# A change to a kernel

A Trainium2 kernel in raw Bass. Each change is traced through the code before it is run; then its result is given, and at the end why.

## The inputs

From the reference program:

~~~python
kernel_name = 'mk_conv_preact_d2_conv_nchw384_r2_e15f68'
~~~

The reference program's inputs, by name, type and shape:

~~~text
x: float32 [16, 192, 32, 32]
L0_conv_in_proj_w: float32 [844, 192]
L0_conv_conv_w: float32 [448, 1, 3, 3]
L0_conv_conv_b: float32 [448]
L0_conv_dt_bias: float32 [12]
L0_conv_A_log: float32 [12]
L0_conv_D: float32 [12]
L0_conv_norm_w: float32 [384]
L0_conv_norm_b: float32 [384]
L0_conv_out_proj_w: float32 [192, 384]
L1_conv_W_proj: float32 [416, 192]
L1_conv_b_proj: float32 [416]
L1_conv_A_log: float32 [192, 16]
L1_conv_D: float32 [192]
L1_conv_dt_bias: float32 [192]
L1_conv_W_out: float32 [192, 192]
L1_conv_b_out: float32 [192]
~~~

## The kernel

This version passes the check below. Parts that the changes do not touch are left out, as marked.

~~~python
from contextlib import ExitStack
import concourse.bass as bass
from concourse import mybir
ALU = mybir.AluOpType
ACT = mybir.ActivationFunctionType
F32 = mybir.dt.float32
BF16 = mybir.dt.bfloat16
AX_X = mybir.AxisListType.X
P = 128
B, C, H, W = 16, 192, 32, 32
L = H * W
Q = 128
NCH = L // Q
CB_ = C - P
GROUP = 6
GEPS = 1e-5
LEPS = 1e-5
DI = 384
NS = 32
NH = 12
HD = 32
XM = DI // P
CONVD = DI + 2 * NS
PROJ0 = 2 * DI + 2 * NS + NH
ZD = DI + NH
HPB = 4
NRB = NH // HPB
MASKED = -1e30
S1 = 16
PROJ1 = 2 * C + 2 * S1
BLK = 32
SG = P // BLK
NG = S1 // SG
NB = C // BLK
WB = P // BLK
HALF = L // 2
# ... lines 37 to 43 stand in the diff
CONV_ORDER = (0, 3, 1, 2)
CONV_AT = (3, 5, 7, 10)
IM_AT = (2, 3, 4, 7)
IM_FILLS = (2, 6, 4, 9)
CONV_BANKS = ((6, 7), (4, 5), (6, 7), (4, 5))
BC_CONV = 1
PW = W + 1
TAPW = 6
IML = (H + 2) * PW + 1
IMB = (H // 2 + 2) * PW + 1
STAGE = IML + 2
BSTAGE = IMB + 2
SSD_AT = 13
SSD_LAST = 9
# ... lines 58 to 64 stand in the diff
PIECE = (0, 2)
MID = 1
P1_TILES = (("dA", 0), ("BC", 0), ("xA", 0), ("xdB", 0), ("xdB", 1), ("dA", 1), ("xA", 1), ("BC", 1))
K_BC, K_XA, K_MID, K_D2, K_X2 = 2, 3, 5, 6, 7
K_ALL = len(P1_TILES)
BC_STORE_AT, MID_STORE_AT, LAST_STORE_AT = 5, 6, 8
OUT_AT = 19
SLOTS_DU, DRING, WRING, HRING, CRING = 4, 3, 2, 3, 6
LEAD = 3
BATCH = 2
BATCHES = UNITS // BATCH
HALF_BATCHES = HU // BATCH
WIDE = NG * WB
WIDE_BATCHES = WIDE // BATCH
def unit(i):
    p = i % HU
    if p < WIDE:
        return p // WB, p % WB
    return (p - WIDE) // (NB - WB), WB + (p - WIDE) % (NB - WB)
def last_of_group(i0, g):
# ... lines 85 to 94 stand in the diff
FIRST_USE = [min(i for i in range(UNITS) if block_load(i) == j) for j in range(LOADS)]
LAST_USE = [max(i for i in range(UNITS) if block_load(i) == j) for j in range(LOADS)]
class Signal:
    def __init__(self, sem, per_image):
        self.sem, self.per_image = sem, per_image
    def at(self, n, k):
        return n * self.per_image + k
class Steps:
    def __init__(self, eng, raised, n):
        self.eng, self.raised, self.n, self.done = eng, raised, n, 0
    def __call__(self, ins):
        self.done += 1
        ins.then_inc(self.raised.sem, 1)
        self.eng.wait_ge(self.raised.sem, self.raised.at(self.n, self.done))
def build(nc, scratch, x_d, inw_d, cw_d, cb_d, dtb_d, alog0_d, d0_d, nw_d, nb_d, outw_d,
          wp_d, bp_d, alog1_d, d1_d, dtb1_d, wo_d, bo_d, out_d):
    with ExitStack() as ctx:
        def sb(name, shape, dt=F32):
            return ctx.enter_context(nc.sbuf_tensor(name, shape, dt))
        def sem(name):
            return ctx.enter_context(nc.semaphore(name))
        def sig(name, per_image):
            return Signal(sem(name), per_image)
        bank = [ctx.enter_context(nc.psum_tensor(f"bank{i}", [P, 512], F32)) for i in range(8)]
        B_GATE, B_OUT, B_YSUM = 0, 1, 2
        B_XY, B_CBT, B_STATE = 3, 4, 5
        B_LAST = ((6, 7), (0, 1))
        FILL_BANKS = (3, 4, 5)
        B_CSUM = 3
        ROW_BANKS = (6, 6, 7)
        P1_BANKS = (3, 4, 5, 6, 7, 3, 5, 6)
        ident = sb("ident", [P, P])
# ... lines 127 to 189 left out
        at = [0]
# ... lines 191 to 199 left out
        im = [ssd[:, o:o + 2 * IML].rearrange("p (k d) -> p k d", d=IML) for o in (6 * HALF, 0)]
        imb = ssd[:, 6 * HALF + 2 * IML:6 * HALF + 2 * IML + 2 * IMB].rearrange("p (k d) -> p k d", d=IMB)
        x1a = [sb(f"x1a{p}", [P, L]) for p in range(2)]
        x1b = [sb(f"x1b{p}", [CB_, L]) for p in range(2)]
        xcm = sb("xcm", [P, 3, HALF])
        bcrep = sb("bcrep", [P, NG, 2, HALF])
        delta = sb("delta", [P, 3, HALF])
        u1 = sb("u1", [P, 3, HALF])
        durep = sb("durep", [P, SLOTS_DU, 2, HALF])
        dec = sb("dec", [P, DRING, HALF])
        def decay_of(i):
            return dec[:, DECAY_HOME[i] - 8, :] if DECAY_HOME[i] >= 8 else bank[DECAY_HOME[i]][:, :]
        wr = sb("wr", [P, WRING, HALF])
        bcm = ssd[0:2 * S1, 12 * HALF:14 * HALF].rearrange("p (h t) -> p h t", h=2)
        kept = scratch.rearrange("a w c l -> a (w c l)").rearrange("a (h c k t) -> a h c k t", h=2, c=C, k=2)
        bc_d = nc.dram_tensor("bc_rows", (2, S1, 2, HALF), F32, kind="Internal").ap()
        hst = sb("hst", [P, HRING, HALF])
        carry = sb("carry", [P, HU])
        hc = sb("hc", [P, CRING, HALF])
        cwr = hc[:, 0, 0:8 * 9].rearrange("p (b t) -> p b t", t=9)
        eye = hc[:, 1, 0:BLK]
        y1a = sb("y1a", [P, HALF])
        y1b = sb("y1b", [P, HALF])
        attv = ssd[:, 0:2 * NH * Q]
        sp_e = attv[:, 0:3 * HALF].rearrange("p (c d) -> p c d", d=HALF)
        sp_l = attv[:, 3 * HALF:6 * HALF].rearrange("p (c d) -> p c d", d=HALF)
# ... lines 226 to 258 left out
        row_ps = sig("row_ps", NCH * NRB)
        row_exp = sig("row_exp", NCH * NRB)
# ... lines 261 to 292 left out
        w_made = sig("w_made", UNITS)
        decay_ready = sig("decay_ready", UNITS)
        scanned = sig("scanned", UNITS)
        carried = sig("carried", HU)
        hc_ready = sig("hc_ready", UNITS)
        y_sum_ps = sig("y_sum_ps", BATCHES)
        y1_copied = sig("y1_copied", 4)
        x1_ps = sig("x1_ps", 4)
        o1_ps = sig("o1_ps", 4)
# ... lines 302 to 362 left out
        def _(sp):
# ... lines 364 to 410 left out
            assert n[0] == NLOADS, n
# ... lines 412 to 422 left out
            def read_block(j, par):
                hf, k = divmod(j, NB)
                src = kept[par, hf, k * BLK:(k + 1) * BLK, :, :].rearrange("d k t -> d (k t)").unsqueeze(1)
                dst = durep[:, j % SLOTS_DU, :, :].rearrange("p k t -> p (k t)")
                sp.dma_start(dst, bc(src, [BLK, SG, 2 * HALF])).then_inc(du_read[j % SLOTS_DU].sem, 16)
            def read_rows(hf, g):
                src = bc_d[hf, SG * g:SG * (g + 1), :, :].rearrange("n w t -> n (w t)").unsqueeze(0)
                dst = bcrep[:, g, :, :].rearrange("p w t -> p (w t)")
                sp.dma_start(dst, bc(src, [BLK, SG, 2 * HALF])).then_inc(bc_read[g].sem, 16)
            def reads(b, s, par, prev):
                if s == 0:
                    sp.wait_ge(kept_first.sem, kept_first.at(b, 16 * 2))
                    read_block(0, par)
                    read_block(1, par)
                    sp.wait_ge(kept_bc.sem, kept_bc.at(b, 16 * 2))
                    read_rows(0, 0)
                if s == 1:
                    if prev:
                        sp.wait_ge(scanned.sem, scanned.at(b - 1, LAST_USE[LOADS - 2] + 1))
                    read_block(2, par)
                    read_rows(0, 1)
                if s == 2:
                    if prev:
                        sp.wait_ge(scanned.sem, scanned.at(b - 1, LAST_USE[LOADS - 1] + 1))
                    read_block(3, par)
                    if prev:
                        sp.wait_ge(hc_ready.sem, hc_ready.at(b - 1, last_of_group(HU, 2) + 1))
                    read_rows(0, 2)
                if s == 3:
                    if prev:
                        sp.wait_ge(hc_ready.sem, hc_ready.at(b - 1, last_of_group(HU, 3) + 1))
                    read_rows(0, 3)
                for j in range(SLOTS_DU, LOADS):
                    free = LAST_USE[j - SLOTS_DU]
                    if s == free + LEAD:
                        sp.wait_ge(scanned.sem, scanned.at(b, free + 1))
                        read_block(j, par)
                for g in range(NG):
                    free = last_of_group(0, g)
                    if s == free + LEAD + 1:
                        sp.wait_ge(hc_ready.sem, hc_ready.at(b, free + 1))
                        read_rows(1, g)
            def shifted_copies(n, u, scan):
                m = CONV_ORDER[u]
                sp.wait_ge(fill_copied.sem, fill_copied.at(n, IM_FILLS[u]))
                if m == 1 and scan:
                    sp.wait_ge(delta_ready.sem, delta_ready.at(n - 1, 3))
                if m == 2:
                    sp.wait_ge(conv_ps.sem, conv_ps.at(n, 1))
                src, dst, w, slot = (stage[m % 2], im[m % 2], IML, m % 2) if m < XM else (bcst, imb, IMB, 2)
                for q in range(2):
                    for x in range(2):
                        for k in range(2):
# ... lines 476 to 482 stand in the diff
                        sp.dma_start(out_d[b - 1, P:C, :], x1b[1 - par][:, :]).then_inc(stored.sem, 16)
                    if scan:
                        for at, piece, kept in ((MID_STORE_AT, MID, kept_mid), (LAST_STORE_AT, 2, kept_second)):
                            if s == at:
                                sp.wait_ge(delta_ready.sem, delta_ready.at(b, piece + 1))
                                keep(par, 0, delta, piece, kept)
                                sp.wait_ge(u1_later.sem, u1_later.at(b, piece))
                                keep(par, 1, u1, piece, kept)
# ... lines 491 to 497 stand in the diff
                    if first:
                        for u, at in enumerate(IM_AT):
                            if s == at:
                                shifted_copies(b + 1, u, scan)
                if first:
                    sp.wait_ge(u1_first.sem, u1_first.at(b + 1, 1))
                    keep(1 - par, 1, u1, 0, kept_first)
                    if scan:
                        sp.wait_ge(hc_ready.sem, hc_ready.at(b, last_of_group(HU, 0) + 1))
                    keep(1 - par, 0, delta, 0, kept_first)
                    sp.wait_ge(p1_copied.sem, p1_copied.at(b + 1, K_BC))
                    keep_rows(0)
            traffic(-1, 1, False, False, True, True)
            traffic(0, 0, True, False, True, True)
            with sp.Fori(0, (B - 4) // 2) as i:
                traffic(2 * i + 1, 1, True, True, True, True)
                traffic(2 * i + 2, 0, True, True, True, True)
            traffic(B - 3, 1, True, True, True, True)
            traffic(B - 2, 0, True, True, True, False)
            traffic(B - 1, 1, True, True, False, False)
            traffic(B, 0, False, True, False, False)
            sp.wait_ge(stored.sem, B * 32)
        @block.gpsimd
        def _(pool):
            done = [0]
            def made_before(ins):
                done[0] += 1
                ins.then_inc(s_pool, 1)
                pool.wait_ge(s_pool, done[0])
            made_before(nc.gpsimd.memset(wt1b[CB_:P, :], 0.0))
            made_before(nc.gpsimd.memset(wt0b[CB_:P, :], 0.0))
            made_before(nc.gpsimd.memset(xnb[CB_:P, :], 0.0))
# ... lines 530 to 558 left out
            nc.gpsimd.memset(carry[:, :], 0.0).then_inc(s_const, 1)
# ... lines 560 to 588 left out
                nc.gpsimd.tensor_tensor(lrs[:, c % 2:c % 2 + 1], lve[:, c % 2:c % 2 + 1], neghalf[:, 0:1],
                                        ALU.pow).then_inc(lrs_ready.sem, 1)
            def first_block(n, s):
                c = chunk_at(s, 1)
                if c >= 0:
                    if c < NCH - 1:
                        scaled_x(n, c)
                    else:
                        pool.wait_ge(xt_copied.sem, xt_copied.at(n, NCH))
                c = chunk_at(s, 2)
                if c >= 0:
                    plus_dx(n, c)
                c = chunk_at(s, 4)
                if c >= 0:
                    layer_rstd(n, c)
                if s == PRE_AT + 3:
                    group_rstd(n, 1)
            def second_half(n, s, par):
                for piece in (MID, 2):
                    if s == piece + 1:
                        pool.wait_ge(delta_ready.sem, delta_ready.at(n, piece + 1))
                        pool.wait_ge(p1_copied.sem, p1_copied.at(n, (K_MID, K_X2)[piece - 1]))
                        nc.gpsimd.tensor_tensor(u1[:, piece, :], delta[:, piece, :], xcm[:, piece, :], ALU.mult).then_inc(u1_later.sem, 1)
            def states_by_c(n, i, prev):
                hf, (g, k) = i // HU, unit(i)
                pool.wait_ge(scanned.sem, scanned.at(n, i + 1))
                if k == 0:
                    pool.wait_ge(bc_read[g].sem, bc_read[g].at(n, 16 * (hf + 1)))
                if i == last_of_group(0, 0):
                    pool.wait_ge(kept_bc.sem, kept_bc.at(n, 16 * 4))
                if i >= CRING or prev:
                    pool.wait_ge(y_sum_ps.sem, y_sum_ps.at(n, (i - CRING) // BATCH + 1))
# ... lines 621 to 632 stand in the diff
                        first_block(b + 1, s)
                    if more and s == EARLY_AT + 4:
                        group_rstd(b + 2, 0)
            group_rstd(0, 0)
            passes(pool, run)
        @block.scalar
        def _(act):
            nc.scalar.preload_act_table_set(EXP_LN)
            act.wait_ge(s_const, 2)
            for j, (_, n, kn, outs) in enumerate(jobs):
                act.wait_ge(s_wps, j + 1)
                for dst, s, w in outs:
                    src = bank[j % 8][0:kn, s:s + w]
                    nc.scalar.copy(dst, src).then_inc(s_wev, 1)
            act.wait_ge(s_wload, 16 * NLOADS)
            nc.scalar.activation(aneg0[:, :], aneg0[:, :], ACT.Exp).then_inc(s_wev, 1)
            nc.scalar.activation(aneg1[:, :], aneg1[:, :], ACT.Exp).then_inc(s_wev, 1)
            act.wait_ge(s_prep, PREPS)
            def staged(t, r0):
                return t[:, r0 * PW + 1:r0 * PW + 1 + 16 * PW].rearrange("p (r w) -> p r w", w=PW)[:, :, 0:W]
            def copy_conv(n, u):
                m = CONV_ORDER[u]
                act.wait_ge(conv_ps.sem, conv_ps.at(n, u + 1))
                for h in range(2):
                    t = slice(h * HALF, (h + 1) * HALF)
                    for q in range(2):
                        if m < XM:
                            r, r0 = slice(q * 64, q * 64 + 64), slice(h * 64, h * 64 + 64)
                            bias = cb if q == h else cbx
                            ins = nc.scalar.activation(xs[m][r, t], bank[CONV_BANKS[u][q]][r0, :], ACT.Silu, bias=bias[r0, m:m + 1])
                        else:
                            r = slice(64 * h + NS * q, 64 * h + NS * (q + 1))
# ... lines 665 to 668 left out
            def copy_fill(n, k):
                ps = bank[FILL_BANKS[k % 3]]
                act.wait_ge(fill_ps.sem, fill_ps.at(n, k + 1))
                if k == 6:
                    ins = nc.scalar.copy(dtx[:, :, :].rearrange("p c h -> p (c h)"), ps[:, 0:NCH * NH])
                elif k == 4:
                    ins = nc.scalar.copy(staged(bcst, 1), ps[:, :].rearrange("p (r w) -> p r w", w=W))
                elif k == 5:
                    r = 17 * PW + 1
                    nc.scalar.copy(bcst[0:64, r:r + W], ps[0:64, 0:W])
                    ins = nc.scalar.copy(bcst[64:P, 1:W + 1], ps[64:P, 0:W])
                else:
# ... lines 681 to 683 left out
                    ins = nc.scalar.copy(staged(stage[m % 2], 1 + 16 * h), ps[:, :].rearrange("p (r w) -> p r w", w=W))
                ins.then_inc(fill_copied.sem, 1)
            def exp_rows(n, c, r):
                act.wait_ge(row_ps.sem, row_ps.at(n, NRB * c + r + 1))
# ... lines 688 to 695 left out
                ins.then_inc(row_exp.sem, 1)
            def first_block(n, s, step, par, last, again):
# ... lines 698 to 730 left out
                if c >= 0:
# ... lines 732 to 737 left out
                    nc.scalar.copy(xtok[:, c % 2, :], bank[B_XY][:, :]).then_inc(xt_copied.sem, 1)
# ... lines 739 to 743 left out
            def copy_projected(n, k, last):
                act.wait_ge(p1_ps.sem, p1_ps.at(n, k + 1))
                if k == 0 and last:
                    act.wait_ge(kept_mid.sem, kept_mid.at(n - 1, 16 * 4))
                    act.wait_ge(kept_second.sem, kept_second.at(n - 1, 16 * 2))
                what, h = P1_TILES[k]
                ps = bank[P1_BANKS[k]]
                if what == "xdB":
                    rows_h = slice(h * CB_, (h + 1) * CB_)
                    nc.scalar.copy(xcm[rows_h, MID, :], ps[0:CB_, :])
                    nc.scalar.copy(delta[rows_h, MID, :], ps[CB_:P, :]).then_inc(p1_copied.sem, 1)
                elif what == "BC":
                    nc.scalar.copy(bcm[:, h, :], ps[0:2 * S1, :]).then_inc(p1_copied.sem, 1)
                else:
                    dst = {"dA": delta, "xA": xcm}[what][:, PIECE[h], :]
                    nc.scalar.copy(dst, ps[:, :]).then_inc(p1_copied.sem, 1)
            def softplus_parts(n, h, step):
                cc = slice(h, h + 1)
                act.wait_ge(p1_copied.sem, p1_copied.at(n, (1, K_MID, K_D2)[h]))
                act.wait_ge(y_ps.sem, y_ps.at(n, NCH))
                step(nc.scalar.activation(sp_e[:, cc, :], delta[:, cc, :], ACT.Abs))
                nc.scalar.activation(sp_e[:, cc, :], sp_e[:, cc, :], ACT.Exp, scale=-1.0).then_inc(spe_ready.sem, 1)
                act.wait_ge(spe_ready.sem, spe_ready.at(n, h + 1))
                nc.scalar.activation(sp_l[:, cc, :], sp_e[:, cc, :], ACT.Ln, bias=1.0).then_inc(spl_ready.sem, 1)
            def second_half(n, s, par, step):
                if s == 0:
                    softplus_parts(n, MID, step)
                if s == 1:
                    softplus_parts(n, 2, step)
            def decay(n, i, prev, first):
                (g, k), j = unit(i), block_load(i)
                if i == FIRST_USE[j]:
                    read = du_read[j % SLOTS_DU]
                    act.wait_ge(read.sem, read.at(n, 16 * (j // SLOTS_DU + 1)))
# ... lines 778 to 792 stand in the diff
                r = slice(hf * CB_, (hf + 1) * CB_)
                act.wait_ge(y_sum_ps.sem, y_sum_ps.at(n, HALF_BATCHES * (hf + 1)))
                nc.scalar.copy(y1b[r, :], bank[B_YSUM][r, :]).then_inc(y1_copied.sem, 1)
            def finish(n, s, h, par):
                j = s - END_AT[h]
                t = slice(h * HALF, (h + 1) * HALF)
                if j == 1:
                    act.wait_ge(o1_ps.sem, o1_ps.at(n, 2 * h + 1))
                    nc.scalar.activation(x1a[par][:, t], bank[B_LAST[h][0]][:, :], ACT.Identity,
                                         bias=boc[:, 0:1]).then_inc(out_ready.sem, 1)
                if j == 3:
                    act.wait_ge(o1_ps.sem, o1_ps.at(n, 2 * h + 2))
                    nc.scalar.activation(x1b[par][:, t], bank[B_LAST[h][1]][0:CB_, :], ACT.Identity,
                                         bias=boc[0:CB_, 1:2]).then_inc(out_ready.sem, 1)
# ... lines 807 to 828 stand in the diff
                        finish(b - 1, s, 1, 1 - par)
                    if scan:
                        finish(b, s, 0, par)
                assert not first or step.done == ACT_STEPS, step.done
            passes(act, run)
        @block.vector
        def _(dve):
            dve.wait_ge(s_const, 2)
            nc.vector.tensor_reduce(sel[:, :], ident[:, :].rearrange("p (c n) -> p c n", n=SG), AX_X, ALU.add).then_inc(s_prep, 1)
            nc.vector.tensor_reduce(eye, ident[:, :].rearrange("p (g c) -> p c g", c=BLK), AX_X, ALU.add).then_inc(s_prep, 1)
            dve.wait_ge(s_wload, 16 * NLOADS)
            dve.wait_ge(s_prep, 2)
            wv = wcv[:, :, :].rearrange("p (f b) c -> p f b c", f=2)
            taps = [BLK, 24, BLK]
            for r in range(4):
                rows = slice(r * BLK, (r + 1) * BLK)
                for off, tap in ((0, r % 2), (1, 2)):
                    if off == 0 or r % 2:
                        w = cwr[rows, :, :].rearrange("p b t -> p (b t)")[:, tap::3]
                        nc.vector.tensor_tensor(wv[rows, off, :, :], bc(eye[rows, :].unsqueeze(1), taps),
                                                bc(w.unsqueeze(2), taps), ALU.mult).then_inc(s_prep, 1)
            dve.wait_ge(s_wev, copies[-1] + 2)
            nc.vector.tensor_scalar(diag1a[:, :], ident[:, :], d1c[:, 0:1], None, ALU.mult).then_inc(s_prep, 1)
            nc.vector.tensor_scalar(diag1b[:, :], ident[:, :], d1c[:, 1:2], None, ALU.mult).then_inc(s_prep, 1)
            nc.vector.tensor_scalar(aneg0[:, :], aneg0[:, :], -1.0, None, ALU.mult).then_inc(s_prep, 1)
            nc.vector.tensor_scalar(aneg1[:, :], aneg1[:, :], -1.0, None, ALU.mult).then_inc(s_prep, 1)
            dve.wait_ge(s_prep, PREPS)
            def channel_stats(t, k, n, h):
                return nc.vector.bn_stats(st[0:n, k, h, :], t[:, h * HALF:(h + 1) * HALF])
            def channel_moments():
                nc.vector.memset(spare[:, :], 0.0)
                nc.vector.bn_aggr(mv[:, 0, :], st[:, 0, :, :].rearrange("p a s -> p (a s)")).then_inc(stats_ready.sem, 1)
                nc.vector.bn_aggr(mv[0:CB_, 1, :], st[0:CB_, 1, :, :].rearrange("p a s -> p (a s)")).then_inc(stats_ready.sem, 1)
# ... lines 862 to 908 left out
            def attention(n, c):
                dve.wait_ge(row_exp.sem, row_exp.at(n, NRB * (c + 1)))
# ... lines 911 to 1002 left out
                d = delta[:, cc, :]
                softplus(d, sp_e[:, cc, :], sp_l[:, cc, :], u1[:, cc, :], d, step).then_inc(delta_ready.sem, 1)
            def inputs(n, i, prev):
                hf, (g, k), j = i // HU, unit(i), block_load(i)
                if i == FIRST_USE[j]:
                    read = du_read[j % SLOTS_DU]
                    dve.wait_ge(read.sem, read.at(n, 16 * (j // SLOTS_DU + 1)))
                if k == 0:
                    dve.wait_ge(bc_read[g].sem, bc_read[g].at(n, 16 * (hf + 1)))
                for free, store, kept_all in ((LAST_USE[0], kept_mid, 16 * 4), (LAST_USE[2], kept_second, 16 * 2)):
                    if i == free:
                        dve.wait_ge(store.sem, store.at(n, kept_all))
                if i >= WRING or prev:
                    dve.wait_ge(scanned.sem, scanned.at(n, i - WRING + 1))
                nc.vector.tensor_tensor(wr[:, i % WRING, :], durep[:, j % SLOTS_DU, 1, :], bcrep[:, g, 0, :],
                                        ALU.mult).then_inc(w_made.sem, 1)
            def scan_unit(n, i, prev):
                hf, g = i // HU, i % HU
                dve.wait_ge(decay_ready.sem, decay_ready.at(n, i + 1))
                dve.wait_ge(w_made.sem, w_made.at(n, i + 1))
                if i >= HRING or prev:
                    dve.wait_ge(hc_ready.sem, hc_ready.at(n, i - HRING + 1))
                    if HRING <= i < HU + HRING:
                        dve.wait_ge(carried.sem, carried.at(n, i - HRING + 1))
                if hf:
                    dve.wait_ge(carried.sem, carried.at(n, g + 1))
                nc.vector.tensor_tensor_scan(hst[:, i % HRING, :], decay_of(i), wr[:, i % WRING, :],
                                             carry[:, g:g + 1] if hf else 0.0, ALU.mult, ALU.add).then_inc(scanned.sem, 1)
            early = Steps(dve, dve_early_steps, 0)
            loaded_stats(0, early)
            group_deviation(0, 0, early)
            group_variance(0, 0)
            def run(b, par, scan, end, first, more):
# ... lines 1036 to 1051 stand in the diff
                    if first:
                        first_block_later(b + 1, s, step, 1 - par, end)
                    if more and s == EARLY_AT:
                        loaded_stats(b + 2, early)
                    if more and s == EARLY_AT + 2:
                        group_deviation(b + 2, 0, early)
                    if more and s == EARLY_AT + 3:
                        group_variance(b + 2, 0)
                assert not first or step.done == DVE_STEPS, step.done
            passes(dve, run)
        @block.tensor
        def _(pe):
            pe.wait_ge(s_const, 2)
            pe.wait_ge(s_wload, 16 * NLOADS)
            for j, (src, n, kn, outs) in enumerate(jobs):
                if j >= 8:
                    pe.wait_ge(s_wev, copies[j - 8])
                nc.tensor.transpose(bank[j % 8][0:kn, 0:n], src, ident[0:n, 0:n]).then_inc(s_wps, 1)
            pe.wait_ge(s_prep, PREPS)
            pe.wait_ge(s_wev, copies[-1])
            def mm(out, lhsT, rhs, start, stop):
                return nc.tensor.matmul(out, lhsT, rhs, start=start, stop=stop, skip_group_check=True)
            def group_sum(out, stats):
                for m in range(2):
                    mm(out[:, m:m + 1], ga[:, m * P:(m + 1) * P], stats[0], True, False)
                    ins = mm(out[:, m:m + 1], gb[:, m * P:(m + 1) * P], stats[1], False, True)
                return ins
            def group_means(n, g):
                pe.wait_ge(stats_ready.sem, stats_ready.at(n, 2 * g + 2))
                group_sum(bank[4 - g][:, 0:2], (mv[:, 0, 0:1], mv[:, 1, 0:1])).then_inc(gmean_ps.sem, 1)
            def group_variances(n, g):
                pe.wait_ge(gdev_ready.sem, gdev_ready.at(n, g + 1))
                group_sum(bank[4][:, 2:4], (gq[:, 0:1], gq[:, 1:2])).then_inc(gvar_ps.sem, 1)
            def fill(n, k):
# ... lines 1086 to 1096 left out
                elif k in (4, 5):
                    w0 = ZD + DI
                    for h, (t0, w) in enumerate(((0, HALF), (HALF, HALF)) if k == 4 else ((HALF, W), (HALF - W, W))):
# ... lines 1100 to 1102 left out
                else:
                    m, h = FILL_TILES[k]
                    w0 = ZD + m * P
                    t = slice(h * HALF, (h + 1) * HALF)
# ... lines 1107 to 1111 left out
            def conv(n, u):
# ... lines 1113 to 1116 left out
                elif u >= 2:
# ... lines 1118 to 1120 left out
                for y in range(3):
                    for off in range(2):
                        for h in range(2):
                            for q in range(2):
                                for k in range(2):
# ... lines 1126 to 1129 left out
                                    elif h == 0:
# ... lines 1131 to 1208 left out
            def first_block(n, s, again):
# ... lines 1210 to 1224 left out
                if c >= 0:
# ... lines 1226 to 1228 left out
                    if c >= 1:
                        pe.wait_ge(row_exp.sem, row_exp.at(n, NRB * c - 1))
# ... lines 1231 to 1239 left out
                if c >= 0:
                    if c >= 1:
                        from_state(n, c)
                    pe.wait_ge(row_exp.sem, row_exp.at(n, NRB * c + 1))
# ... lines 1244 to 1247 left out
                if c >= 0:
                    if c >= 1:
                        pe.wait_ge(row_exp.sem, row_exp.at(n, NRB * c))
# ... lines 1251 to 1264 left out
            def project(n, k):
# ... lines 1266 to 1268 left out
                t = slice(h * HALF, (h + 1) * HALF)
                mm(o[0:w, :], wt1a[:, c0:c0 + w], xna[:, t], True, False)
                mm(o[0:w, :], wt1b[:, c0:c0 + w], xnb[:, t], False, True).then_inc(p1_ps.sem, 1)
            def start_rest(n, hf):
                r = slice(hf * CB_, (hf + 1) * CB_)
                pe.wait_ge(y1_copied.sem, y1_copied.at(n, 2 * hf + 1))
                pe.wait_ge(p1_copied.sem, p1_copied.at(n, K_MID))
                mm(bank[B_YSUM][r, :], diag1b[:, r], xcm[:, MID, :], True, False)
            def sum_states(n, k, prev):
                hf, kk = k // HALF_BATCHES, k % HALF_BATCHES
                if kk == 0:
                    if hf or prev:
                        pe.wait_ge(y1_copied.sem, y1_copied.at(n, 2 * hf))
                    pe.wait_ge(p1_copied.sem, p1_copied.at(n, (K_XA, K_X2)[hf]))
                    mm(bank[B_YSUM][:, :], diag1a[:, :], xcm[:, PIECE[hf], :], True, False)
                pe.wait_ge(hc_ready.sem, hc_ready.at(n, BATCH * (k + 1)))
                for i in range(BATCH * k, BATCH * (k + 1)):
                    g, blk = unit(i)
                    r0 = BLK * blk if blk < WB else hf * CB_ + BLK * (blk - WB)
                    ins = mm(bank[B_YSUM][r0:r0 + BLK, :], sel[:, :], hc[:, i % CRING, :], False, g == NG - 1)
                ins.then_inc(y_sum_ps.sem, 1)
            def finish(n, s, h, par):
                j = s - END_AT[h]
                if not 0 <= j < END_STEPS:
                    return
                r = slice(h * CB_, (h + 1) * CB_)
                t = slice(h * HALF, (h + 1) * HALF)
                m, late = divmod(j, 2)
                w, x1 = (P, CB_)[m], (x1a, x1b)[m]
                c = slice(m * P, m * P + w)
                o = bank[B_LAST[h][m]][0:w, :]
                if not late:
                    mm(o, ident[0:w, 0:w], x1[par][:, t], True, False).then_inc(x1_ps.sem, 1)
                else:
                    pe.wait_ge(x1_ps.sem, x1_ps.at(n, 2 * h + m + 1))
# ... lines 1304 to 1322 stand in the diff
                        if s == SSD_AT + 5:
                            pe.wait_ge(out_ready.sem, out_ready.at(b - 1, 4))
# ... lines 1325 to 1332 stand in the diff
                        finish(b, s, 0, par)
                    if more and s == EARLY_AT + 1:
                        pe.wait_ge(p1_copied.sem, p1_copied.at(b + 1, 2))
                        group_means(b + 2, 0)
                    if more and s == EARLY_AT + 2:
                        group_variances(b + 2, 0)
            group_means(0, 0)
            group_variances(0, 0)
            passes(pe, run)
EXP_LN = "natural_log_exp_and_others"
NLOADS = 65
PREPS = 12
DVE_STEPS = 35
DVE_EARLY_STEPS = 4
ACT_STEPS = 2
DVE_MID_STEPS = 6
ACT_MID_STEPS = 2
FILL_TILES = {0: (0, 0), 1: (0, 1), 2: (1, 0), 3: (1, 1), 7: (2, 0), 8: (2, 1)}
TINY = 1.1754944e-38
_INS = [("x", (B, C, L)), ("L0_conv_in_proj_w", (PROJ0, C)), ("L0_conv_conv_w", (CONVD, 9)),
        ("L0_conv_conv_b", (CONVD,)), ("L0_conv_dt_bias", (NH,)), ("L0_conv_A_log", (NH,)),
        ("L0_conv_D", (NH,)), ("L0_conv_norm_w", (DI,)), ("L0_conv_norm_b", (DI,)),
        ("L0_conv_out_proj_w", (C, DI)), ("L1_conv_W_proj", (PROJ1, C)), ("L1_conv_b_proj", (PROJ1,)),
        ("L1_conv_A_log", (C, S1)), ("L1_conv_D", (C,)), ("L1_conv_dt_bias", (C,)),
        ("L1_conv_W_out", (C, C)), ("L1_conv_b_out", (C,))]
def kernel(**inputs):
    import numpy as _np
    import concourse.bacc as _bacc
    from concourse import mybir as _mybir
    from concourse.bass_utils import run_bass_kernel_spmd as _run
    nc = _bacc.Bacc("TRN2", target_bir_lowering=False, num_devices=1)
    arrays, args = {}, []
    for name, shape in _INS:
        a = _np.ascontiguousarray(inputs[name]).reshape(shape)
# ... lines 1367 to 1373 left out
~~~

## The check

Each version is built for the chip and then run in the instruction-level simulator with its race detector on. The run must end, and the outputs must be finite and agree with the reference within bounds. A version can fail by a data race, a semaphore race, a deadlock, NaN or inf, wrong values, a read of memory that it has not written, or a refusal by the build. The simulator fills memory that was never written with NaN and refuses most reads of bytes that still belong to an earlier tile.

## Change 1, to the kernel above

~~~diff
--- before.py
+++ after.py
@@ -37,7 +37,10 @@
 CPH = HALF // Q
 HU = NG * NB
 UNITS = 2 * HU
-SLOTS = UNITS
+STEPS = 48
+UNITS_IN_STEP = [1, 1, 1, 1, 3, 1, 2, 1, 2, 1, 1, 2] + 28 * [1] + [0, 1, 0, 1, 0, 0, 1, 0]
+assert len(UNITS_IN_STEP) == STEPS and sum(UNITS_IN_STEP) == UNITS
+UNITS_AT = [range(sum(UNITS_IN_STEP[:s]), sum(UNITS_IN_STEP[:s + 1])) for s in range(STEPS)]
 FILLS = 9
 FILL_AT = (0, 0, 1, 1, 1, 1, 2, 2, 2)
 FILL_COPY_AT = (0, 0, 1, 1, 2, 2, 2, 3, 3)
@@ -58,7 +61,7 @@
 PRE_AT = SSD_AT + 2 * (NCH - 1) + SSD_LAST
 P1_AT = (4, 4, 5, 7, 7, 8, 9, 10)
 EARLY_AT = 41
-END_AT = (38, 10)
+END_AT = (31, 10)
 END_STEPS = 4
 COL_DB, COL_D, COL_BC = C, 2 * P, 2 * C
 WCOLS = 2 * C + 2 * S1
@@ -85,10 +88,11 @@
     return i0 + WIDE + (NB - WB) * (g + 1) - 1
 def block_load(i):
     return i // HU * NB + unit(i)[1]
+FRONT_UNITS, LAST_UNITS = 10, 42
 def decay_bank(i):
-    if i < 8 or i >= 38:
+    if i < FRONT_UNITS or i >= LAST_UNITS:
         return i % 2
-    return 6 + i % 2 if 31 <= i < 36 else None
+    return None
 DECAY_HOME = [i % DRING + 8 if decay_bank(i) is None else decay_bank(i) for i in range(UNITS)]
 DECAY_BEFORE = [max((j for j in range(i - UNITS, i) if DECAY_HOME[j % UNITS] == DECAY_HOME[i])) for i in range(UNITS)]
 LOADS = 2 * NB
@@ -476,7 +480,7 @@
                             r, r0 = (2 * q + x) * BLK, (2 * q + k) * BLK
                             sp.dma_start(dst[r:r + BLK, k, :], src[r0:r0 + BLK, x:x + w]).then_inc(im_landed[slot].sem, 16)
             def traffic(b, par, scan, end, first, load_next):
-                for s in range(SLOTS):
+                for s in range(STEPS):
                     if end and s == OUT_AT:
                         sp.wait_ge(out_ready.sem, out_ready.at(b - 1, 4))
                         sp.dma_start(out_d[b - 1, 0:P, :], x1a[1 - par][:, :]).then_inc(stored.sem, 16)
@@ -491,7 +495,8 @@
                         if s == BC_STORE_AT:
                             sp.wait_ge(p1_copied.sem, p1_copied.at(b, K_ALL))
                             keep_rows(1)
-                        reads(b, s, par, end)
+                        for i in UNITS_AT[s]:
+                            reads(b, i, par, end)
                     if load_next and s == PRE_AT + 2:
                         sp.wait_ge(x1_ready.sem, x1_ready.at(b + 1, 2 * NCH))
                         load_x(b + 2)
@@ -621,12 +626,13 @@
                 nc.gpsimd.tensor_tensor(hc[:, i % CRING, :], hst[:, i % HRING, :], bcrep[:, g, 1, :],
                                         ALU.mult).then_inc(hc_ready.sem, 1)
             def run(b, par, scan, end, first, more):
-                for s in range(SLOTS if scan or first else 2):
-                    if s < 2:
-                        if end:
-                            states_by_c(b - 1, UNITS - 2 + s, False)
-                    elif scan:
-                        states_by_c(b, s - 2, end)
+                for s in range(STEPS if scan or first else 2):
+                    for i in UNITS_AT[s]:
+                        if i < 2:
+                            if end:
+                                states_by_c(b - 1, UNITS - 2 + i, False)
+                        elif scan:
+                            states_by_c(b, i - 2, end)
                     if scan:
                         second_half(b, s, par)
                     if first:
@@ -778,15 +784,15 @@
                 free = DECAY_BEFORE[i]
                 if free >= 0 or prev:
                     act.wait_ge(scanned.sem, scanned.at(n, free + 1))
-                if first and i == 31:
-                    act.wait_ge(row_exp.sem, row_exp.at(n + 1, NRB * NCH))
-                if first and i == 38:
+                if first and i == LAST_UNITS:
                     act.wait_ge(gated.sem, gated.at(n + 1, NCH))
-                if first and i == 39:
+                if first and i == LAST_UNITS + 1:
                     act.wait_ge(x1_ready.sem, x1_ready.at(n + 1, 2 * NCH))
                 nc.scalar.activation(decay_of(i), durep[:, j % SLOTS_DU, 0, :], ACT.Exp,
                                      scale=aneg1[:, g * NB + k:g * NB + k + 1]).then_inc(decay_ready.sem, 1)
-            def copy_wide(n, hf):
+            def copy_wide(n, hf, prev):
+                if hf or prev:
+                    act.wait_ge(o1_ps.sem, o1_ps.at(n, 2 * hf))
                 act.wait_ge(y_sum_ps.sem, y_sum_ps.at(n, HALF_BATCHES * hf + WIDE_BATCHES))
                 nc.scalar.copy(y1a[:, :], bank[B_YSUM][:, :]).then_inc(y1_copied.sem, 1)
             def copy_rest(n, hf):
@@ -807,22 +813,24 @@
             def run(b, par, scan, end, first, more):
                 step = Steps(act, act_steps, b + 1)
                 mid_step = Steps(act, act_mid_steps, b)
-                for s in range(SLOTS if scan or first else END_AT[1] + END_STEPS):
+                for s in range(STEPS if scan or first else END_AT[1] + END_STEPS):
                     if scan:
-                        decay(b, s, end, first)
+                        for i in UNITS_AT[s]:
+                            decay(b, i, end, first)
                     if scan:
                         second_half(b, s, par, mid_step)
                     if first:
                         first_block(b + 1, s, step, 1 - par, scan, end)
                     if scan:
-                        if 2 <= s < HU + 2:
-                            act.wait_ge(scanned.sem, scanned.at(b, s - 1))
-                            nc.scalar.copy(carry[:, s - 2:s - 1], hst[:, (s - 2) % HRING, HALF - 1:HALF]).then_inc(carried.sem, 1)
-                        for hf in range(2):
-                            if s == hf * HU + BATCH * WIDE_BATCHES + 2:
-                                copy_wide(b, hf)
-                        if s == HU + 2:
-                            copy_rest(b, 0)
+                        for i in UNITS_AT[s]:
+                            if 2 <= i < HU + 2:
+                                act.wait_ge(scanned.sem, scanned.at(b, i - 1))
+                                nc.scalar.copy(carry[:, i - 2:i - 1], hst[:, (i - 2) % HRING, HALF - 1:HALF]).then_inc(carried.sem, 1)
+                            for hf in range(2):
+                                if i == hf * HU + BATCH * WIDE_BATCHES + 2:
+                                    copy_wide(b, hf, end)
+                            if i == HU + 2:
+                                copy_rest(b, 0)
                     if end:
                         if s == 2:
                             copy_rest(b - 1, 1)
@@ -1036,16 +1044,18 @@
                 step = Steps(dve, dve_steps, b + 1)
                 early = Steps(dve, dve_early_steps, b + 2)
                 mid_step = Steps(dve, dve_mid_steps, b)
-                for s in range(SLOTS if scan or first else END_AT[1] + END_STEPS):
+                for s in range(STEPS if scan or first else END_AT[1] + END_STEPS):
                     if first:
                         first_block_soon(b + 1, s, step, 1 - par, scan, end)
-                    if s == 0:
-                        if end:
-                            scan_unit(b - 1, UNITS - 1, False)
-                    elif scan:
-                        scan_unit(b, s - 1, end)
+                    for i in UNITS_AT[s]:
+                        if i == 0:
+                            if end:
+                                scan_unit(b - 1, UNITS - 1, False)
+                        elif scan:
+                            scan_unit(b, i - 1, end)
+                        if scan:
+                            inputs(b, i, end)
                     if scan:
-                        inputs(b, s, end)
                         for piece in (MID, 2):
                             if s == piece:
                                 softplus_piece(b, piece, mid_step)
@@ -1304,19 +1314,22 @@
                     pe.wait_ge(y1_copied.sem, y1_copied.at(n, 2 * (h + 1)))
                     mm(o, wo1a[:, c], y1a[:, :], False, False)
                     mm(o, wo1b[r, c], y1b[r, :], False, True).then_inc(o1_ps.sem, 1)
+            def sums(b, i, scan, end):
+                if i in (0, BATCH):
+                    if end:
+                        sum_states(b - 1, BATCHES - 2 + i // BATCH, False)
+                elif scan and i > 2 and (i - 2) % BATCH == 0:
+                    sum_states(b, (i - 2) // BATCH - 1, end)
+                for hf in range(2):
+                    if scan and i == hf * HU + WIDE + 3:
+                        start_rest(b, hf)
             def run(b, par, scan, end, first, more):
-                for s in range(SLOTS if scan or first else END_AT[1] + END_STEPS):
-                    if s in (0, BATCH):
-                        if end:
-                            sum_states(b - 1, BATCHES - 2 + s // BATCH, False)
-                    elif scan and s > 2 and (s - 2) % BATCH == 0:
-                        sum_states(b, (s - 2) // BATCH - 1, end)
-                    for hf in range(2):
-                        if scan and s == hf * HU + WIDE + 3:
-                            start_rest(b, hf)
+                for s in range(STEPS if scan or first else END_AT[1] + END_STEPS):
+                    for i in UNITS_AT[s]:
+                        sums(b, i, scan, end)
                     if end:
                         if scan and s == END_AT[1]:
-                            pe.wait_ge(scanned.sem, scanned.at(b, 8))
+                            pe.wait_ge(scanned.sem, scanned.at(b, FRONT_UNITS))
                         if not scan and s == END_AT[1]:
                             pe.wait_ge(scanned.sem, scanned.at(b - 1, UNITS))
                         finish(b - 1, s, 1, 1 - par)
@@ -1325,8 +1338,6 @@
                     if scan:
                         if first and s == END_AT[0]:
                             pe.wait_ge(row_exp.sem, row_exp.at(b + 1, NRB * NCH))
-                        if s == END_AT[0]:
-                            pe.wait_ge(scanned.sem, scanned.at(b, 36))
                     if first:
                         first_block(b + 1, s, end if scan else None)
                     if scan:
~~~

### Trace

1. The hunks, in order.
- Constants: `SLOTS` becomes `STEPS = 48`, plus `UNITS_IN_STEP` and `UNITS_AT`.
- `END_AT[0]` goes from 38 to 31, which moves `finish(b, s, 0, par)` on banks 6 and 7.
- `decay_bank`: units 0..9 and 42..47 use banks 0/1; the rest use the `dec` ring; banks 6/7 are dropped.
- SP: step loop, with `reads` called per unit.
- Pool: `states_by_c` per unit.
- ACT `decay`: the `row_exp` wait goes, and the `gated` and `x1_ready` waits move to units 42 and 43. `copy_wide` gains an `o1_ps` wait.
- ACT `run`: decay, carry and y1 copies per unit.
- DVE `run`: `scan_unit` and `inputs` interleaved per unit.
- PE: `sums` per unit; the `scanned` wait goes from 8 to `FRONT_UNITS`; the wait for `scanned` 36 goes.

2. Table. NB = 6, NG = 4, WB = 4, HU = 24, UNITS = 48, WIDE = 16, HALF_BATCHES = 12. The first 12 entries sum to 17, then 28, then 3: total 48 over 48 entries, so the assert holds. Step 4 holds units 4,5,6; step 6 holds 8,9; step 8 holds 11,12; step 11 holds 15,16. Step s in 12..39 holds unit s+5. Units 45, 46, 47 fall at steps 41, 43, 46. Steps 0..3 hold units 0..3, so tails keyed to units 0, 1, 2 stay on their old steps.

3. Do three units in step 4 make ACT and DVE wait on each other? ACT issues decay 4, 5, 6. Unit 6 has home bank 0, `DECAY_BEFORE` 4, so it waits `scanned` 5, which is scan 4, done in DVE's step 4 at loop unit 5. That scan needs `hc_ready` 2 and `carried` 2. Carry 1 is ACT's loop unit 3, step 3. Scan 4 also needs decay 4, already issued. Then scan 5 needs `carried` 3, the carry of unit 2, which ACT does at loop unit 4 of step 4, after its `first_block`; that needs only `scanned` 3. The chain advances. ACT's `first_block` at step 4 lies in left-out lines; the printed helper it would call there, `copy_conv`, waits on a PE count. No printed line closes a cycle.

4. The other wide steps. Step 6: decay 9 waits `scanned` 8 (scan 7, DVE loop unit 8); scan 7 needs `carried` 5, carry 4, ACT loop unit 6 in step 4; scan 8 needs carry 5, ACT step 5. Step 8: scan 11 needs `carried` 9, carry 8, ACT loop unit 10, step 7. Step 11: decay 16 waits `scanned` 14, and scan 15 needs carry 12, ACT loop unit 14, step 10. All producers precede.

5. Pool and PE. State i runs at Pool loop unit i+2 and waits `y_sum_ps` `(i - 6)//2 + 1`. For i = 6 that is 1, from `sum_states(0)` at PE loop unit 4, which needs `hc_ready` 2, Pool loop unit 3. `sum_states(1)` at unit 6, step 4, needs state 3, Pool loop unit 5. Scan 5 needs `hc_ready` 3, Pool loop unit 4 of step 4, which needs only `scanned` 3. No cycle. The tails, `sum_states(b - 1, 22)` and `(b - 1, 23)`, run at units 0 and 2, and ACT's `copy_rest(b-1, 1)` stays at step 2.

6. Decay ring. Units 10..41 use slots i%3. Unit 12 has slot 0; unit 9 is a bank unit, so its predecessor is unit 39 of the previous image. Unit 13 waits `scanned` 11 (unit 10). Unit 41 waits `scanned` 39. `DECAY_BEFORE` is computed from the new homes, so every slot is guarded by its own last reader.

7. Banks 0 and 1. Unit 9, at step 6, is the last front unit. At step 10 PE waits `scanned.at(b, FRONT_UNITS)` = 10, which covers scans 0..9, before writing through `finish(b - 1, s, 1, ...)`. DVE scans unit 9 at loop unit 10, step 7, so it is reachable. Is b = 0, which has no `end`, left open? `sum_states(6)` at unit 16, step 11, waits `hc_ready` 14; Pool raises that after `scanned` 14, before any SSD work at step 13. This closes through the transitive chain.

8. Back units. Unit 42 is at step 37, formerly the wait sat at step 38. Is `gated.at(n+1, NCH)` made by then? The last chunk starts at step 27 and `SSD_LAST` is 9, so its last stage is step 36. ACT has issued its own step 36 before it waits. `x1_ready` is waited at step 38. Gate and output reads therefore end before decays 42 and 43 write banks 0 and 1. The stage offsets are partly left out.

9. Banks 6 and 7 with `finish` at 31..34. Rows use banks 6, 6, 7. PE waits `row_exp.at(b + 1, NRB * NCH)` = 24 at step 31, before its own `first_block`. Could rows remain to be issued there? The removed ACT wait for the same count stood in decay 31, before ACT's `first_block` at step 31, and ACT itself raises `row_exp`; so all exponentials were issued by ACT's step 30. Could other `first_block` work touch these banks in steps 31..36? The earlier version held decays 31..35 in them after only that wait, so the remaining work there keeps off them. The removed `scanned` 36 wait protected those decays, which no longer exist. Projections on banks 3..7 start at PRE_AT+4 = 40, and bank 6 is reached at 43, after ACT's reads at steps 32 and 34.

10. Can ACT stall on `finish`? At step 32 ACT waits `o1_ps` 1. PE issues it at step 32 before its `first_block`, after `x1_ps` (its own) and `y1_copied` 2. `copy_wide(0)` is unit 18, step 13, and `copy_rest(0)` unit 26, step 21. Both precede 31.

11. `y1a` reuse. `copy_wide(1)` is unit 42, step 37, and waits `o1_ps.at(n, 2)`, raised by PE in steps 32 and 34: half 0's reads are done. `copy_wide(0)` at step 13 waits `o1_ps.at(n, 0)` = 4n, the whole of the previous image, whose last increment is PE step 13. Is that a deadlock? PE's step 13 does `sum_states(7)` (needs `hc_ready` 16, state 15 at Pool step 12), then finish j = 3, needing `x1_ps` and `y1_copied.at(b-1, 4)` from ACT step 2. Neither needs ACT past this copy. `start_rest`, which needs the copy, is unit 19, step 14. Closed.

12. SP. `read_block(4)` is at unit 15, waiting `scanned` 13; DVE's `inputs` 12 waited `kept_mid` first, at step 8, and SP stores MID at step 5. `kept_second` is waited at unit 14, step 10, against the store at step 8. SP reaches step 8 with reads up to unit 10, whose waits concern only the previous image, so nothing circles.

13. Legality: the moved instructions keep their engines; the Trainium skill says PSUM must be guarded by bank × quadrant, which steps 7 to 9 satisfy. No buffer grows.

14. Weighing: no fault is found. The riskiest new access is PE's write of bank 6 at step 31 beside the next image's attention rows; `row_exp` 24 closes it. The residual risk is a left-out wait in step 4 or 31..37 forming a cycle. The forecast is a pass.

Verdict before the run: it passes the check (chance of passing: 87 in 100).

### Result

The version passed the check.

## Why change 1 passed

A near version failed with a data race:

~~~text
RaceCondition: Single-core race (core 0)
WRITE(y1a) without proper synchronization with prior op READ(y1a) which is PE instruction #1594, but this WRITE is only synchronized with PE instructions through #1593.
Prior Instruction I-13083 :  PE Matmult wait:S[y1_copied]>=R[PE_tmp_13070] out=[dt.float32@bank1_set:[[512, 64], [1, 512]]] in=[dt.float32@y1a_set:[[512, 128], [1, 512]], dt.float32@wo1a_set+128:[[192, 128], [1, 64]]] start_tensor_calc=False stop_tensor_calc=False tile_size=(128, 64) tile_position=(0, 0) 
[cut]
~~~

From that version to this one (the hunks that bear on the fault; 3 others are left out):

~~~diff
--- before.py
+++ after.py
@@ -62,5 +62,5 @@
 P1_AT = (4, 4, 5, 7, 7, 8, 9, 10)
 EARLY_AT = 41
-END_AT = (38, 10)
+END_AT = (31, 10)
 END_STEPS = 4
 COL_DB, COL_D, COL_BC = C, 2 * P, 2 * C
@@ -793,5 +791,7 @@
                 nc.scalar.activation(decay_of(i), durep[:, j % SLOTS_DU, 0, :], ACT.Exp,
                                      scale=aneg1[:, g * NB + k:g * NB + k + 1]).then_inc(decay_ready.sem, 1)
-            def copy_wide(n, hf):
+            def copy_wide(n, hf, prev):
+                if hf or prev:
+                    act.wait_ge(o1_ps.sem, o1_ps.at(n, 2 * hf))
                 act.wait_ge(y_sum_ps.sem, y_sum_ps.at(n, HALF_BATCHES * hf + WIDE_BATCHES))
                 nc.scalar.copy(y1a[:, :], bank[B_YSUM][:, :]).then_inc(y1_copied.sem, 1)
@@ -829,5 +829,5 @@
                             for hf in range(2):
                                 if i == hf * HU + BATCH * WIDE_BATCHES + 2:
-                                    copy_wide(b, hf)
+                                    copy_wide(b, hf, end)
                             if i == HU + 2:
                                 copy_rest(b, 0)
~~~

The fragile place is the reuse of `y1a`. With the unit table, loop unit 18 falls in step 13, so ACT's `copy_wide(b, 0)` overwrites `y1a` in the step where PE's `finish(b - 1, s, 1, ...)` reaches j = 3 and reads it.

The near version's `copy_wide` waited only for `y_sum_ps` 8. PE raises that in `sum_states(b, 7)`, at step 13 just before the finish. The message fits: the reader has `out` in bank1 on 64 partitions and `wo1a_set+128`, which is h = 1, m = 1. The write was ordered only through PE #1593, not #1594. That the writer is `copy_wide(b, 0)` is likely; the message cut shows no writer.

Here `act.wait_ge(o1_ps.sem, o1_ps.at(n, 2 * hf))` waits for 4n, whose last increment sits on the `wo1b` matmul after that read. In the kernel before the change, unit 18 was step 18, so `y_sum_ps` 8 already followed the finish.

For hf = 1 the same wait asks for o1_ps 2. With `END_AT[0]` = 31 PE raises it by step 34, before the overwrite at step 37. With 38 the half-0 reads would come after it (not run separately).

The deciding rule, that an overwrite by another engine must be ordered after the last read, as a wait for the increment on a later matmul of the reader does here, comes from the message and the code.

On a chip. No chip run of this version is shown, and a pass in the simulator leaves that open.

The trace in hindsight. Step 11 decided it: the o1_ps waits for `y1a`, placed after the reads, with no cycle.

Step 5, "needs only `scanned` 3", is false when `prev` holds: state 2 also waits `y_sum_ps.at(n, -1)`, raised by `sum_states(b - 1, 22)` at PE unit 0.

Step 12, "SP stores MID at step 5", is false: `MID_STORE_AT` is 6. Its "waits concern only the previous image" is also false: unit 0 waits `kept_first.at(b, 16 * 2)` and `kept_bc.at(b, 16 * 2)`. Neither error makes a cycle.

Step 10, "PE issues it at step 32 before its `first_block`", is false: in PE's `run`, `finish(b, s, 0, par)` stands after `first_block(b + 1, s, ...)`. ACT's `finish` also stands after its own `first_block`, so this closes no cycle in the printed lines.

Steps 3, 8 and 9 leaned on left-out stages; step 9's projection steps assume `P1_AT` counts from `PRE_AT`. The pass settles those doubts for the simulator only. Step 14 ranked bank 6 riskiest, while the near run failed at `y1a`; with `END_AT[0]` still 38 it did not try the bank 6 write at step 31.

To carry over. When units are repacked into fewer steps, recheck each buffer overwritten once per half or image: an overwriting engine other than the reader must be ordered after the last read, for instance by a wait on an increment on that read or on a later compute instruction of the reader, not by a wait on one that merely used to come later.
